# A change to a kernel

A Trainium2 kernel in Tile for eight cores. Each change is traced through the code before it is run; then its result is given, and at the end why.

## The inputs

From the reference program:

~~~python
kernel_name = 'mk_macaron_d1_jaxref_r4_a3cb0b'
~~~

The reference program's inputs, by name, type and shape, before any split over the cores:

~~~text
L0_attn_x: bfloat16 [2, 2048, 256]
L0_attn_Wq: bfloat16 [256, 256]
L0_attn_bq: bfloat16 [256]
L0_attn_Wk: bfloat16 [256, 1024]
L0_attn_bk: bfloat16 [1024]
L0_attn_Wv: bfloat16 [256, 1024]
L0_attn_bv: bfloat16 [1024]
L0_attn_Wo: bfloat16 [1024, 256]
L0_attn_bo: bfloat16 [256]
L0_attn_Wc: bfloat16 [16, 64]
L0_ffn_W_r: bfloat16 [256, 256]
L0_ffn_W_k: bfloat16 [256, 256]
L0_ffn_W_v: bfloat16 [256, 256]
L0_ffn_mu_r: bfloat16 [256]
L0_ffn_mu_k: bfloat16 [256]
~~~

## The kernel

This version passes the check below.

~~~python
import numpy as np
from concourse import bass, mybir
bf16 = mybir.dt.bfloat16
f32 = mybir.dt.float32
AF = mybir.ActivationFunctionType
OP = mybir.AluOpType
ALL = ("core_a", "core_b", "hbm")
G8 = [list(range(8))]
EPS = 1e-5
def input_shard_spec():
    return {
        "L0_attn_x": ("core_a", None, None),
        "L0_attn_Wq": (None, ALL),
        "L0_attn_bq": (ALL,),
        "L0_attn_Wk": (None, ALL),
        "L0_attn_bk": (ALL,),
        "L0_attn_Wv": (None, ALL),
        "L0_attn_bv": (ALL,),
    }
def _select_table():
    t = np.zeros((8, 32, 8), np.float32)
    for c in range(8):
        b, r = divmod(c, 4)
        for i in range(4):
            k = 4 * i + r - 1
            if k >= 0:
                t[c, k, i] = 1.0
                t[c, 8 * (k // 4) + 4 * b + k % 4, 4 + i] = 1.0
    return t
def kernel(tc, ins, outs):
    nc = tc.nc
    x = ins["L0_attn_x"]
    W = {k: ins["L0_ffn_W_" + k] for k in "rkv"}
    table = nc.inline_tensor(_select_table(), name="halo_select")
    from contextlib import ExitStack
    with ExitStack() as es:
        cst = es.enter_context(tc.sbuf_pool(name="cst", bufs=1))
        sm = es.enter_context(tc.sbuf_pool(name="sm", bufs=8))
        wk = es.enter_context(tc.sbuf_pool(name="wk", bufs=4))
        pp = es.enter_context(tc.sbuf_pool(name="pp", bufs=5))
        ps_o = es.enter_context(tc.psum_pool(name="ps_o", bufs=2))
        es_x = es.enter_context(ExitStack())
        ps_x = es_x.enter_context(tc.psum_pool(name="ps_x", bufs=5))
        es.enter_context(tc.manual_schedule(engines={mybir.EngineType.PE}))
        def const(shape, dt, name):
            return cst.tile(shape, dt, name=name)
        wld = {k: const([128, 2, 256], bf16, "wld_" + k) for k in "rkv"}
        xb = const([128, 4, 256], bf16, "xb")
        xh = const([16, 256], bf16, "xh")
        sel32 = const([32, 8], f32, "sel32")
        mu = const([128, 2, 2], bf16, "mu")
        wq = const([128, 2, 32], bf16, "wq")
        wcp = const([128, 128], bf16, "wcp")
        bqp = const([128, 1], bf16, "bqp")
        bk = const([128, 1], bf16, "bk")
        wkk = const([128, 2, 128], bf16, "wkk")
        wv = const([128, 2, 128], bf16, "wv")
        wo = const([128, 8, 256], bf16, "wo")
        bvp = const([128, 128], bf16, "bvp")
        bo = const([1, 256], bf16, "bo")
        one1 = const([1, 128], bf16, "one1")
        xa = [const([128, 8, 256], bf16, f"xa{i}") for i in range(4)]
        yr = [const([128, 8, 128], bf16, f"yr{i}") for i in range(4)]
        og = [const([128, 8, 256], bf16, f"og{i}") for i in range(4)]
        hal = const([32, 256], bf16, "hal")
        qT = [[const([128, 512], bf16, f"qT{b}{i}") for i in range(4)] for b in range(2)]
        kT = [[const([128, 512], bf16, f"kT{b}{i}") for i in range(4)] for b in range(2)]
        V = [[const([128, 4, 2, 65], bf16, f"v{b}{i}") for i in range(4)] for b in range(2)]
        ident = const([128, 128], bf16, "ident")
        mhalf = const([128, 4], f32, "mhalf")
        dummy = const([128, 1], f32, "dummy")
        wz = const([128, 512], bf16, "wz")
        nc.vector.memset(wz[:], 0.0)
        nc.vector.memset(ident[:], 1.0)
        nc.vector.memset(mhalf[:], -0.5)
        for b in range(2):
            for i in (1, 2, 3):
                nc.vector.memset(kT[b][i][:], 0.0)
        nc.scalar.dma_start(out=wld["k"][:], in_=W["k"].rearrange("(a p) c -> p a c", p=128))
        nc.gpsimd.dma_start(out=mu[:, 1, :], in_=ins["L0_ffn_mu_k"].rearrange("(a p) -> p a", p=128))
        nc.gpsimd.dma_start(out=mu[:, 0, :], in_=ins["L0_ffn_mu_r"].rearrange("(a p) -> p a", p=128))
        nc.scalar.dma_start(out=xh[:], in_=x[0].rearrange("(k p) f -> k p f", p=128)[:, 127, :])
        pid = nc.sync.partition_id()
        rr = nc.sync.snap(pid % 4) if hasattr(nc.sync, "snap") else pid % 4
        xv = x[0].rearrange("(i q p) f -> q p i f", i=4, q=4, p=128)
        nc.sync.dma_start(out=xb[:, 0, :], in_=xv[bass.ds(rr, 1), :, 0, :].rearrange("o p f -> (o p) f"))
        nc.sync.dma_start(out=sel32[:], in_=table[bass.ds(pid, 1), :, :].rearrange("o p f -> (o p) f"))
        nc.scalar.dma_start(out=wld["r"][:], in_=W["r"].rearrange("(a p) c -> p a c", p=128))
        nc.sync.dma_start(out=wld["v"][:], in_=W["v"].rearrange("(a p) c -> p a c", p=128))
        nc.sync.dma_start(out=xb[:, 1:4, :], in_=xv[bass.ds(rr, 1), :, 1:4, :].rearrange("o p i f -> (o p) i f"))
        warm_t = ps_x.tile([128, 512], f32, tag="warm", bufs=1, name="warm")
        def warm(n, cols=512, out=None):
            for _ in range(n):
                nc.tensor.matmul((warm_t[:] if out is None else out)[:, 0:cols], lhsT=wz[:, 0:128], rhs=wz[:, 0:cols], start=True, stop=True,
                                 skip_group_check=True)
        warm(8)
        nc.gpsimd.affine_select(out=ident[:], in_=ident[:], pattern=[[-1, 128]], compare_op=OP.is_equal,
                                fill=0.0, base=0, channel_multiplier=1)
        nc.gpsimd.memset(wcp[:], 0.0)
        nc.gpsimd.memset(bqp[:], 0.0)
        wcT = const([128, 144], bf16, "wcT")
        wko = const([128, 2, 144], bf16, "wko")
        nc.gpsimd.memset(wcT[:, 128:144], 0.0)
        nc.gpsimd.memset(wko[:, :, 128:144], 0.0)
        nc.gpsimd.memset(one1[:], 1.0)
        for b in range(2):
            for i in range(4):
                nc.gpsimd.memset(V[b][i][:, :, :, 64:65], 1.0)
        nc.scalar.activation(dummy[:], mhalf[:, 0:1], AF.Exp)
        nc.sync.dma_start(out=wkk[:], in_=ins["L0_attn_Wk"].rearrange("(a p) c -> p a c", p=128))
        nc.sync.dma_start(out=wcp[16:32, 0:64], in_=ins["L0_attn_Wc"][:, :])
        nc.sync.dma_start(out=wcp[80:96, 64:128], in_=ins["L0_attn_Wc"][:, :])
        nc.sync.dma_start(out=wq[:], in_=ins["L0_attn_Wq"].rearrange("(a p) c -> p a c", p=128))
        bq_ = ins["L0_attn_bq"].rearrange("(h p o) -> h p o", h=2, o=1)
        nc.sync.dma_start(out=bqp[0:16, :], in_=bq_[0])
        nc.sync.dma_start(out=bqp[64:80, :], in_=bq_[1])
        nc.sync.dma_start(out=bk[:], in_=ins["L0_attn_bk"].rearrange("(p o) -> p o", o=1))
        nc.sync.dma_start(out=wv[:], in_=ins["L0_attn_Wv"].rearrange("(a p) c -> p a c", p=128))
        nc.sync.dma_start(out=bvp[:], in_=ins["L0_attn_bv"][:].partition_broadcast(128))
        nc.sync.dma_start(out=wo[:], in_=ins["L0_attn_Wo"].rearrange("(a p) c -> p a c", p=128))
        nc.sync.dma_start(out=bo[:], in_=ins["L0_attn_bo"].rearrange("(o f) -> o f", o=1))
        cc = es.enter_context(tc.collective(
            replica_groups=G8, sems=16,
            shared_outs=[t[:] for t in xa + yr + og] + [hal[:]]))
        sems = list(cc.sems)
        def bcast(dst, src, **kw):
            s = sems.pop(0)
            inc = cc.remote_dma_broadcast_einops(dst, src, remote_sem=s, **kw)
            cc.wait_inc(s, inc, acquire=[dst])
        x_open = [True]
        clock = [0.0]
        there = {}
        def arrive(i):
            there[i] = clock[0] + 3.4
        early = [True]
        def psum(shape, dt, name):
            if x_open[0]:
                return ps_x.tile(shape, dt, tag="x", name=name)
            return ps_o.tile(shape, dt, tag="o", name=name)
        def copy_out(dst, src):
            if early[0]:
                nc.scalar.copy(dst, src)
            else:
                nc.vector.tensor_copy(dst, src)
        def ln_stats(src, n):
            st = sm.tile([n, 6], f32, name="st", tag="st")
            nc.vector.bn_stats(st[:], src)
            mv = sm.tile([n, 2], f32, name="mv", tag="mv")
            nc.vector.bn_aggr(mv[:], st[:])
            ve = sm.tile([n, 1], f32, name="ve", tag="ve")
            nc.vector.tensor_scalar(ve[:], mv[:, 1:2], EPS, None, op0=OP.add)
            rs = sm.tile([n, 1], f32, name="rs", tag="rs")
            nc.gpsimd.tensor_tensor(rs[:], ve[:], mhalf[:n, 0:1], op=OP.pow)
            return mv, rs
        def ln_apply(src, dst, st):
            nc.vector.tensor_scalar(dst, src, st[0][:, 0:1], st[1][:], op0=OP.subtract, op1=OP.mult)
        def transposed(src):
            pt = psum([128, 2, 128], bf16, "ptx")
            for ct in range(2):
                nc.tensor.transpose(pt[:, ct, :], src[:, ct * 128:(ct + 1) * 128], ident[:])
            return pt
        wT = {}
        def ffn(xt, resid, out, halo=None):
            pk = psum([128, 2, 128], f32, "pk")
            for s in range(2):
                if s == 1 and halo is not None:
                    halo()
                for jt in range(2):
                    for ct in range(2):
                        nc.tensor.matmul(pk[:, jt, :], lhsT=wT["k"][s][:, ct, jt * 128:(jt + 1) * 128],
                                         rhs=xt[:, ct, 1 - s:129 - s], start=(s == 0 and jt == 0 and ct == 0),
                                         stop=(s == 1 and ct == 1), skip_group_check=True)
            rk = wk.tile([128, 2, 128], bf16, name="rk", tag="rk")
            if early[0]:
                nc.scalar.activation(rk[:], pk[:], AF.Relu)
            else:
                nc.vector.tensor_scalar(rk[:], pk[:], 0.0, None, op0=OP.max)
            if not early[0]:
                yield 0.55, 0
            pr = psum([128, 256], f32, "pr")
            n = 0
            for s in range(2):
                for ct in range(2):
                    nc.tensor.matmul(pr[:], lhsT=xt[:, ct, 1 - s:129 - s], rhs=wT["r"][s][:, ct, :],
                                     start=(n == 0), stop=(n == 3))
                    n += 1
            if early[0]:
                yield 0.8
            k2 = wk.tile([128, 2, 128], bf16, name="k2", tag="k2")
            nc.vector.tensor_tensor(k2[:], rk[:], rk[:], op=OP.mult)
            th = wk.tile([128, 256], f32, name="th", tag="th")
            nc.scalar.activation(th[:], pr[:], AF.Tanh, scale=0.5)
            if not early[0]:
                yield 0.55, 1.0
            pv = psum([128, 256], f32, "pv")
            for jt in range(2):
                nc.tensor.matmul(pv[:], lhsT=k2[:, jt, :], rhs=wT["v"][:, jt, :], start=(jt == 0), stop=(jt == 1))
            if early[0]:
                yield 0.3
            u = wk.tile([128, 256], f32, name="u", tag="u")
            nc.vector.scalar_tensor_tensor(u[:], th[:], 1.0, pv[:], op0=OP.add, op1=OP.mult)
            nc.vector.tensor_tensor(out, u[:], resid, op=OP.add)
        xnh = const([16, 256], bf16, "xnh")
        xt1 = [const([128, 2, 129], bf16, f"xt1_{i}") for i in range(4)]
        x1 = [const([128, 256], f32, f"x1_{i}") for i in range(4)]
        def stage1(i):
            st = ln_stats(xb[:, i, :], 128)
            yield 0
            xn = wk.tile([128, 256], bf16, name="xn", tag="xn")
            ln_apply(xb[:, i, :], xn[:], st)
            pt = transposed(xn)
            if early[0]:
                yield 0.1
            copy_out(xt1[i][:, :, 1:129], pt[:])
            yield 0.1, 0.8
            yield from ffn(xt1[i], xb[:, i, :], x1[i][:])
            st = ln_stats(x1[i][:], 128)
            if early[0]:
                yield 0
            xn2 = wk.tile([128, 256], bf16, name="xn2", tag="xn")
            ln_apply(x1[i][:], xn2[:], st)
            if not early[0]:
                yield 0.3, 3.2, 1.9
            pt = transposed(xn2)
            if early[0]:
                yield 0.1
            xs = wk.tile([128, 2, 128], bf16, name="xs", tag="xs")
            copy_out(xs[:], pt[:])
            bcast(xa[i][:], xs[:].rearrange("p a t -> p (a t)"), repeat="R p f -> S p R f")
            arrive(i)
        sel = const([32, 8], bf16, "sel")
        muf = const([128, 2, 2], f32, "muf")
        omu = const([128, 2, 2], f32, "omu")
        wT["v"] = const([128, 2, 256], bf16, "wvT")
        for k in "kr":
            wT[k] = (const([128, 2, 256], bf16, f"w{k}T1"), const([128, 2, 256], bf16, f"w{k}T2"))
        def weight_t(k):
            pt = ps_x.tile([128, 2, 256], bf16, tag="x", name="pt")
            for ct in range(2):
                for dt_ in range(2):
                    nc.tensor.transpose(pt[:, ct, dt_ * 128:(dt_ + 1) * 128],
                                        wld[k][:, dt_, ct * 128:(ct + 1) * 128], ident[:])
            return pt
        s1 = [stage1(i) for i in range(4)]
        sth = ln_stats(xh[:], 16)
        nc.vector.tensor_copy(muf[:, 1, :], mu[:, 1, :])
        nc.vector.tensor_scalar(omu[:, 1, :], mu[:, 1, :], -1.0, 1.0, op0=OP.mult, op1=OP.add)
        ptk = weight_t("k")
        for s, m_ in ((0, muf), (1, omu)):
            for ct in range(2):
                nc.scalar.activation(wT["k"][s][:, ct, :], ptk[:, ct, :], AF.Copy, scale=m_[:, 1, ct:ct + 1])
        warm(1)
        next(s1[0])
        ln_apply(xh[:], xnh[:], sth)
        nc.vector.tensor_copy(sel[:], sel32[:])
        nc.vector.tensor_copy(muf[:, 0, :], mu[:, 0, :])
        nc.vector.tensor_scalar(omu[:, 0, :], mu[:, 0, :], -1.0, 1.0, op0=OP.mult, op1=OP.add)
        ptr = weight_t("r")
        for ct in range(2):
            nc.scalar.activation(wT["r"][1][:, ct, :], ptr[:, ct, :], AF.Copy, scale=omu[:, 0, ct:ct + 1])
        ph = ps_x.tile([128, 2, 4], f32, tag="x", name="ph")
        for ct in range(2):
            nc.tensor.matmul(ph[:, ct, :], lhsT=xnh[:, ct * 128:(ct + 1) * 128], rhs=sel[0:16, 0:4],
                             start=True, stop=True)
        next(s1[0])
        for i in range(4):
            nc.vector.tensor_copy(xt1[i][:, :, 0:1], ph[:, :, i:i + 1])
        ptv = weight_t("v")
        next(s1[0])
        warm(2, 256)
        nc.vector.tensor_tensor(wT["r"][0][:], ptr[:], muf[:, 0, :].unsqueeze(2).to_broadcast([128, 2, 256]), op=OP.mult)
        nc.scalar.mul(wT["v"][:], ptv[:], 0.25)
        next(s1[1])
        next(s1[0])
        next(s1[0])
        wkT = const([128, 2, 128], bf16, "wkT")
        wcomb = const([128, 2, 128], bf16, "wcomb")
        bcomb = const([128, 1], f32, "bcomb")
        bkc = const([128, 1], f32, "bkc")
        def prep_q():
            pq = psum([128, 3, 128], bf16, "pq")
            for ct in range(2):
                nc.tensor.transpose(pq[:, ct, :], wkk[:, ct, :], ident[:])
            nc.tensor.transpose(pq[:, 2, :], wcp[:], ident[:])
            nc.scalar.copy(wkT[:], pq[:, 0:2, :])
            nc.scalar.copy(wcT[:, 0:128], pq[:, 2, :])
            yield
            pw = psum([128, 2, 128], f32, "pw")
            for ct in range(2):
                nc.tensor.matmul(pw[:, ct, :], lhsT=wkT[:, ct, :], rhs=wcT[:, 0:128], start=True, stop=True)
            nc.scalar.copy(wko[:, :, 0:128], pw[:])
            pb = psum([128, 2], f32, "pb")
            for s_ in range(2):
                nc.tensor.matmul(pb[:, s_:s_ + 1], lhsT=wcT[:, 16 * s_:16 * s_ + 128], rhs=bk[:], start=True, stop=True)
            nc.gpsimd.tensor_copy(wcomb[:], wko[:, :, 0:128])
            nc.gpsimd.tensor_copy(wcomb[:].rearrange("p a (h d) -> p a h d", h=2)[:, :, :, 0:16],
                                  wq[:].rearrange("p a (h d) -> p a h d", h=2))
            nc.scalar.activation(bcomb[:], pb[:, 0:1], AF.Identity, bias=bqp[:])
            nc.scalar.copy(bkc[:], pb[:, 1:2])
        Y = [const([128, 8, 128], bf16, f"Y{i}") for i in range(4)]
        rec = const([128, 2, 8, 4], f32, "rec")
        def project(b, i):
            if not x_open[0]:
                while i not in there:
                    yield 0, 0.5
                if there[i] > clock[0]:
                    yield 0, there[i] - clock[0]
            xv_ = xa[i][:].rearrange("p r (a t) -> p a r t", a=2)
            p_ = psum([128, 512], f32, "pqk")
            for ct in range(2):
                nc.tensor.matmul(p_[:], lhsT=wcomb[:, ct, :], rhs=xv_[:, ct, 4 * b:4 * b + 4, :],
                                 start=(ct == 0), stop=(ct == 1))
            nc.vector.tensor_scalar(qT[b][i][:], p_[:], bcomb[:], None, op0=OP.add)
            if i == 0:
                p_ = psum([128, 512], f32, "pk0")
                for ct in range(2):
                    nc.tensor.matmul(p_[:], lhsT=wko[:, ct, 16:144], rhs=xv_[:, ct, 4 * b:4 * b + 4, :],
                                     start=(ct == 0), stop=(ct == 1))
                nc.scalar.activation(kT[b][i][:], p_[:], AF.Identity, bias=bkc[:])
                yield 1.06, 0
            else:
                for h in range(2):
                    nc.sync.dma_start(out=kT[b][i][64 * h:64 * h + 16, :], in_=qT[b][i][64 * h + 16:64 * h + 32, :])
                yield 0.55, 0, 0.7
            p_ = psum([128, 4, 128], f32, "pvv")
            for q in range(4):
                for ct in range(2):
                    nc.tensor.matmul(p_[:, q, :], lhsT=xv_[:, ct, 4 * b + q, :], rhs=wv[:, ct, :],
                                     start=(ct == 0), stop=(ct == 1))
            nc.vector.tensor_tensor(V[b][i][:, :, :, 0:64], p_[:].rearrange("p q (h l) -> p q h l", h=2),
                                    bvp[:].rearrange("p (h l) -> p h l", h=2).unsqueeze(1).to_broadcast([128, 4, 2, 64]),
                                    op=OP.add)
            yield 0.55, 0, 0.6
        def out_proj(po, yT, kts=range(8)):
            for kt in kts:
                nc.tensor.matmul(po[:], lhsT=yT[:, kt, :], rhs=wo[:, kt, :], start=(kt == 0), stop=False)
            if kts[-1] == 7:
                nc.tensor.matmul(po[:], lhsT=one1[:], rhs=bo[:], start=False, stop=True)
        def finalize(i):
            tail = i == 3
            yT = wk.tile([128, 8, 128], bf16, name="yT", tag="yT")
            if tail:
                pts = [psum([128, 4, 128], bf16, "pty") for _ in range(2)]
                for z in range(2):
                    for kt in range(4):
                        nc.tensor.transpose(pts[z][:, kt, :], yr[i][:, 4 * z + kt, :], ident[:])
                nc.scalar.copy(yT[:, 0:4, :], pts[0][:])
                nc.vector.tensor_copy(yT[:, 4:8, :], pts[1][:])
                warm(3, 256, tail_t)
            else:
                for z in range(2):
                    if z:
                        yield 0.35, 0.3
                    pt = psum([128, 4, 128], bf16, "pty")
                    for kt in range(4):
                        nc.tensor.transpose(pt[:, kt, :], yr[i][:, 4 * z + kt, :], ident[:])
                    nc.vector.tensor_copy(yT[:, 4 * z:4 * z + 4, :], pt[:])
            yield 0.35, 0.9
            po = psum([128, 256], f32, "po")
            if tail:
                out_proj(po, yT)
            else:
                for z in range(3):
                    if z:
                        yield 0.45, 0, 0, True
                    out_proj(po, yT, [(0, 1, 2), (3, 4, 5), (6, 7)][z])
            x2 = wk.tile([128, 256], f32, name="x2", tag="x2")
            nc.vector.tensor_tensor(x2[:], po[:], x1[i][:], op=OP.add)
            st = ln_stats(x2[:], 128)
            xn3 = wk.tile([128, 256], bf16, name="xn3", tag="xn3")
            ln_apply(x2[:], xn3[:], st)
            if tail:
                warm(10, 256, tail_t)
            bcast(hal[8 * i:8 * i + 8, :], xn3[127:128, :], repeat="R p f -> S (R p) f")
            yield 0.45, 3.4, 1.7
            pt = transposed(xn3)
            xt = wk.tile([128, 2, 129], bf16, name="xt3", tag="xt3")
            copy_out(xt[:, :, 1:129], pt[:])
            if tail:
                warm(2, 256, tail_t)
            yield 0.2, 1.5
            def halo():
                ph = psum([128, 2, 1], f32, "ph3")
                n = 8 * (i + 1)
                for ct in range(2):
                    nc.tensor.matmul(ph[:, ct, :], lhsT=hal[0:n, ct * 128:(ct + 1) * 128],
                                     rhs=sel[0:n, 4 + i:5 + i], start=True, stop=True)
                nc.vector.tensor_copy(xt[:, :, 0:1], ph[:])
            ob = wk.tile([128, 256], bf16, name="ob", tag="ob")
            if not tail:
                halo()
                yield 0.05, 0.6
            yield from ffn(xt, x2[:], ob[:], halo=halo if tail else None)
            bcast(og[i][:], ob[:], repeat="R p f -> S p R f")
            for b in range(2):
                (nc.scalar if tail and b else nc.sync).dma_start(out=outs[0][b, 512 * i:512 * i + 512, :].rearrange("(r p) f -> p r f", p=128),
                                  in_=og[i][:, 4 * b:4 * b + 4, :])
        steps = [(b, g, p) for i in range(4) for b in range(2) for g in (2 * i, 2 * i + 1)
                 for p in [g] + list(range(g))]
        S_t, P_t, acc_t = {}, {}, {}
        def qk(t):
            b, g, p = steps[t]
            S = S_t[t] = ps_s.tile([128, 2, 512], f32, tag="S", name="S")
            for kt in range(2):
                d = 128 if (p == g and kt == 1) else 0
                ki, kq = divmod(2 * p + kt, 4)
                for h in range(2):
                    hs = slice(64 * h, 64 * h + 64)
                    nc.tensor.matmul(S[:, h, 256 * kt:256 * kt + 256 - d],
                                     lhsT=kT[b][ki][hs, kq * 128:(kq + 1) * 128],
                                     rhs=qT[b][g // 2][hs, 256 * (g % 2) + d:256 * (g % 2) + 256],
                                     start=True, stop=True)
        def softexp(t):
            b, g, p = steps[t]
            S = S_t.pop(t)
            P = P_t[t] = pp.tile([128, 2, 512], bf16, tag="P", name="P")
            n = 384 if p == g else 512
            nc.scalar.activation(P[:, :, 0:n], S[:, :, 0:n], AF.Exp, scale=0.125)
            if p == g:
                for kt in range(2):
                    nc.gpsimd.affine_select(out=P[:, :, 256 * kt:256 * kt + 128], in_=P[:, :, 256 * kt:256 * kt + 128],
                                            pattern=[[0, 2], [1, 128]], compare_op=OP.is_ge, fill=0.0,
                                            base=0, channel_multiplier=-1)
        units = [(b, g) for i in range(4) for b in range(2) for g in (2 * i, 2 * i + 1)]
        whole = set(units[:4] + units[-1:])
        def av(t):
            b, g, p = steps[t]
            P = P_t.pop(t)
            first, last = p == g, p == (g - 1 if g else 0)
            full = (b, g) in whole
            if first:
                z0 = units.index((b, g)) % 2
                acc_t[(b, g)] = [ps_a.tile([128, 2, 2, 65], f32, tag=f"acc{z}", name=f"acc{z}")
                                 for z in ([z0] if full else [0, 1])]
            acc = acc_t[(b, g)]
            for kt in range(2):
                ki, kq = divmod(2 * p + kt, 4)
                for h in range(2):
                    for qb in range(2):
                        if first and kt == 1 and qb == 0:
                            continue
                        col = 256 * kt + 128 * qb - (128 if first and kt == 1 else 0)
                        for z in range(len(acc)):
                            zs = slice(0, 128) if full else slice(64 * z, 64 * z + 64)
                            nc.tensor.matmul(acc[z][:, h, qb, :], lhsT=P[zs, h, col:col + 128],
                                             rhs=V[b][ki][zs, kq, h, :],
                                             start=(first and kt == 0 and h == 0 and qb == 0),
                                             stop=(last and kt == 1), skip_group_check=True)
            if last:
                if full:
                    u = acc[0]
                else:
                    lo = wk.tile([128, 2, 2, 65], f32, name="lo", tag="lo")
                    nc.vector.tensor_copy(lo[:], acc[0][:])
                    u = wk.tile([128, 2, 2, 65], f32, name="su", tag="su")
                    nc.vector.tensor_tensor(u[:], lo[:], acc[1][:], op=OP.add)
                rc = rec[:, b, g, :].rearrange("p (h q) -> p h q", h=2)
                nc.vector.reciprocal(rc, u[:, :, :, 64])
                i = g // 2
                s0 = 4 * b + 2 * (g % 2)
                nc.vector.tensor_tensor(
                    Y[i][:, s0:s0 + 2, :].rearrange("p q (h l) -> p h q l", h=2), u[:, :, :, 0:64],
                    rc.unsqueeze(3).to_broadcast([128, 2, 2, 64]), op=OP.mult)
        def hop(task):
            for c in task:
                return c
            return None
        def drain(task):
            for _ in task:
                pass
        pq_ = prep_q()
        hop(pq_)
        hop(s1[1])
        hop(s1[1])
        hop(s1[0])
        drain(pq_)
        hop(s1[1])
        hop(s1[2])
        hop(s1[0])
        hop(s1[0])
        hop(s1[1])
        hop(s1[1])
        hop(s1[2])
        hop(s1[2])
        hop(s1[2])
        warm(4, 256)
        proj = {(b, i): project(b, i) for i in range(4) for b in range(2)}
        hop(proj[(0, 0)])
        hop(s1[2])
        hop(s1[1])
        hop(s1[1])
        hop(s1[2])
        hop(s1[3])
        warm(3, 256)
        es_x.close()
        x_open[0] = False
        ps_s = es.enter_context(tc.psum_pool(name="ps_s", bufs=2))
        ps_a = es.enter_context(tc.psum_pool(name="ps_a", bufs=1))
        qk(0)
        softexp(0)
        class Task:
            def __init__(self, gen, due, ready=0.0):
                self.gen, self.due, self.ready = gen, due, ready
        first_step = {}
        for t, (b, g, p) in enumerate(steps):
            first_step.setdefault((b, g // 2), t)
        tasks = [Task(proj[(b, i)], first_step[(b, i)] - 5) for i in range(1, 4) for b in range(2)]
        tasks += [Task(s1[i], first_step[(0, i)] - 10) for i in (2, 3)]
        tasks.sort(key=lambda k: k.due)
        act_end = [0.0, 0.0]
        sends, starts = {}, {}
        def run(task):
            c = hop(task.gen)
            if c is None:
                tasks.remove(task)
                return
            cost, wait, dve, hold = c + (0, 0.5, False)[len(c) - 1:] if isinstance(c, tuple) else (c, 0, 0.5, False)
            alone[0] = task if hold else None
            clock[0] += cost
            vec[0] = max(vec[0], clock[0]) + dve
            task.ready = clock[0] + wait
        def background(t):
            switch = 0.22
            while True:
                for task in [alone[0]] if alone[0] else tasks:
                    if task.ready <= clock[0] and (clock[0] < act_end[1] and vec[0] < clock[0] + 0.7 or task.due - t < 8 and clock[0] < act_end[1] + 0.3):
                        clock[0] += switch
                        switch = 0.0
                        run(task)
                        break
                else:
                    return
        held = []
        vec = [0.0]
        alone = [None]
        for t in range(len(steps)):
            b, g, p = steps[t]
            if t + 1 < len(steps):
                b1, g1, p1 = steps[t + 1]
                if p1 == g1 and g1 % 2 == 0:
                    while alone[0]:
                        run(alone[0])
                    drain(s1[g1 // 2])
                    drain(proj[(b1, g1 // 2)])
                clock[0] = max(clock[0], act_end[0])
                qk(t + 1)
                clock[0] += 0.33
            if t:
                softexp(t)
            if t == 0:
                hop(proj[(0, 0)])
                hop(proj[(1, 0)])
                clock[0] += 1.6
            if t == 1:
                clock[0] -= 0.4
            if t == 2:
                hop(proj[(1, 0)])
                early[0] = False
                hop(s1[2])
                hop(s1[3])
                clock[0] += 1.2
            act_end = [act_end[1], max(act_end[1], clock[0] - 0.33) + (0.69 if p == g else 0.91)]
            for i in sends.pop(t, ()):
                bcast(yr[i][:], Y[i][:], rearrange="R p S f -> S p R f")
                tasks.append(Task(finalize(i), 1000 + i, clock[0] + 2.6))
            if t:
                hold = steps[t - 1][1] == steps[t - 1][2] and steps[t - 1][:2] not in whole
                if hold and t > 1:
                    background(t)
                for a_ in held + ([] if hold else [t - 1]):
                    clock[0] = max(clock[0], act_end[0] + 0.2)
                    av(a_)
                    clock[0] += 0.27
                    ub, ug, up = steps[a_]
                    if up == max(ug - 1, 0):
                        vec[0] = max(vec[0], clock[0]) + (0.45 if (ub, ug) in whole else 1.1)
                held = [t - 1] if hold else []
                bb, gg, pp_ = steps[t - 1]
                if bb == 1 and gg % 2 == 1 and pp_ == gg - 1 and gg < 7:
                    sends[t + 2] = [gg // 2]
                if not hold and t > 1:
                    background(t)
        av(len(steps) - 1)
        bcast(yr[3][:], Y[3][:], rearrange="R p S f -> S p R f")
        tasks.sort(key=lambda k: k.due)
        for task in tasks:
            drain(task.gen)
        tail_t = ps_s.tile([128, 2, 512], f32, tag="S", name="tail_t")[:, 0, :]
        warm(10, 256, tail_t)
        early_tail = True
        drain(finalize(3))
~~~

## The check

Each version is built for the chip and then run in the instruction-level simulator with its race detector on. The run must end, and the outputs must be finite and agree with the reference within bounds. A version can fail by a data race, a semaphore race, a deadlock, NaN or inf, wrong values, a read of memory that it has not written, or a refusal by the build. The simulator fills memory that was never written with NaN and refuses most reads of bytes that still belong to an earlier tile. Tile gives a tile its slot at its first write; tiles of one tag take their slots in the order in which the code first writes them, while other ready work may be reordered; a deadlock over slots is found when the kernel is built. The race detector takes semaphore waits and drains, with what follows from them, as order. Queue order serves between TensorE's matmuls and transposes, except in the row-tile case below; on another engine it does not order a compute instruction's write after an earlier compute instruction's read, whatever the distance. It also counts as data races, when nothing orders them, two engines on one PSUM bank and 32-partition quadrant, reads included; two matmuls from different row tiles of one tiling mode into one bank and quadrant; and two Pool instructions in which different Q7 cores both read or both write the same 16 partitions, the cores being counted from each operand's start partition. A wait on an engine's compute instruction covers its earlier compute instructions. Most reads of SBUF or PSUM bytes last written under another tensor's name are refused, padding included.

## Change 1, to the kernel above

~~~diff
--- before.py
+++ after.py
@@ -15,7 +15,6 @@
         "L0_attn_Wk": (None, ALL),
         "L0_attn_bk": (ALL,),
         "L0_attn_Wv": (None, ALL),
-        "L0_attn_bv": (ALL,),
     }
 def _select_table():
     t = np.zeros((8, 32, 8), np.float32)
@@ -56,8 +55,9 @@
         wkk = const([128, 2, 128], bf16, "wkk")
         wv = const([128, 2, 128], bf16, "wv")
         wo = const([128, 8, 256], bf16, "wo")
-        bvp = const([128, 128], bf16, "bvp")
+        bvc = const([128, 8], bf16, "bvc")
         bo = const([1, 256], bf16, "bo")
+        bo2 = const([1, 256], bf16, "bo2")
         one1 = const([1, 128], bf16, "one1")
         xa = [const([128, 8, 256], bf16, f"xa{i}") for i in range(4)]
         yr = [const([128, 8, 128], bf16, f"yr{i}") for i in range(4)]
@@ -116,7 +116,7 @@
         nc.sync.dma_start(out=bqp[64:80, :], in_=bq_[1])
         nc.sync.dma_start(out=bk[:], in_=ins["L0_attn_bk"].rearrange("(p o) -> p o", o=1))
         nc.sync.dma_start(out=wv[:], in_=ins["L0_attn_Wv"].rearrange("(a p) c -> p a c", p=128))
-        nc.sync.dma_start(out=bvp[:], in_=ins["L0_attn_bv"][:].partition_broadcast(128))
+        nc.sync.dma_start(out=bvc[:], in_=ins["L0_attn_bv"].rearrange("(a p) -> p a", p=128))
         nc.sync.dma_start(out=wo[:], in_=ins["L0_attn_Wo"].rearrange("(a p) c -> p a c", p=128))
         nc.sync.dma_start(out=bo[:], in_=ins["L0_attn_bo"].rearrange("(o f) -> o f", o=1))
         cc = es.enter_context(tc.collective(
@@ -319,23 +319,31 @@
                 nc.scalar.activation(kT[b][i][:], p_[:], AF.Identity, bias=bkc[:])
                 yield 1.06, 0
             else:
-                for h in range(2):
-                    nc.sync.dma_start(out=kT[b][i][64 * h:64 * h + 16, :], in_=qT[b][i][64 * h + 16:64 * h + 32, :])
+                nc.sync.dma_start(out=kT[b][i][0:80, :], in_=qT[b][i][16:96, :])
                 yield 0.55, 0, 0.7
             p_ = psum([128, 4, 128], f32, "pvv")
             for q in range(4):
                 for ct in range(2):
                     nc.tensor.matmul(p_[:, q, :], lhsT=xv_[:, ct, 4 * b + q, :], rhs=wv[:, ct, :],
                                      start=(ct == 0), stop=(ct == 1))
-            nc.vector.tensor_tensor(V[b][i][:, :, :, 0:64], p_[:].rearrange("p q (h l) -> p q h l", h=2),
-                                    bvp[:].rearrange("p (h l) -> p h l", h=2).unsqueeze(1).to_broadcast([128, 4, 2, 64]),
-                                    op=OP.add)
+            (nc.scalar.copy if i == 0 else nc.vector.tensor_copy)(
+                V[b][i][:, :, :, 0:64], p_[:].rearrange("p q (h l) -> p q h l", h=2))
             yield 0.55, 0, 0.6
+        def fold_bv():
+            pb = psum([1, 256], f32, "pbo")
+            for kt in range(8):
+                nc.tensor.matmul(pb[:], lhsT=bvc[:, kt:kt + 1], rhs=wo[:, kt, :], start=(kt == 0), stop=(kt == 7))
+            bof = const([1, 256], f32, "bof")
+            nc.vector.tensor_tensor(bof[:], pb[:], bo[:], op=OP.add)
+            nc.gpsimd.tensor_copy(bo[:], bof[:])
+            nc.gpsimd.tensor_tensor(bo2[:], bof[:], bo[:], op=OP.subtract)
+            yield 1.1, 0
         def out_proj(po, yT, kts=range(8)):
             for kt in kts:
                 nc.tensor.matmul(po[:], lhsT=yT[:, kt, :], rhs=wo[:, kt, :], start=(kt == 0), stop=False)
             if kts[-1] == 7:
-                nc.tensor.matmul(po[:], lhsT=one1[:], rhs=bo[:], start=False, stop=True)
+                nc.tensor.matmul(po[:], lhsT=one1[:], rhs=bo[:], start=False, stop=False)
+                nc.tensor.matmul(po[:], lhsT=one1[:], rhs=bo2[:], start=False, stop=True)
         def finalize(i):
             tail = i == 3
             yT = wk.tile([128, 8, 128], bf16, name="yT", tag="yT")
@@ -505,7 +513,7 @@
         for t, (b, g, p) in enumerate(steps):
             first_step.setdefault((b, g // 2), t)
         tasks = [Task(proj[(b, i)], first_step[(b, i)] - 5) for i in range(1, 4) for b in range(2)]
-        tasks += [Task(s1[i], first_step[(0, i)] - 10) for i in (2, 3)]
+        tasks += [Task(s1[2], -100), Task(s1[3], first_step[(0, 3)] - 10), Task(fold_bv(), 40)]
         tasks.sort(key=lambda k: k.due)
         act_end = [0.0, 0.0]
         sends, starts = {}, {}
@@ -551,14 +559,6 @@
                 hop(proj[(0, 0)])
                 hop(proj[(1, 0)])
                 clock[0] += 1.6
-            if t == 1:
-                clock[0] -= 0.4
-            if t == 2:
-                hop(proj[(1, 0)])
-                early[0] = False
-                hop(s1[2])
-                hop(s1[3])
-                clock[0] += 1.2
             act_end = [act_end[1], max(act_end[1], clock[0] - 0.33) + (0.69 if p == g else 0.91)]
             for i in sends.pop(t, ()):
                 bcast(yr[i][:], Y[i][:], rearrange="R p S f -> S p R f")
@@ -575,6 +575,14 @@
                     if up == max(ug - 1, 0):
                         vec[0] = max(vec[0], clock[0]) + (0.45 if (ub, ug) in whole else 1.1)
                 held = [t - 1] if hold else []
+                if t == 1:
+                    hop(proj[(1, 0)])
+                    clock[0] += 0.55
+                if t == 2:
+                    hop(s1[2])
+                    hop(s1[3])
+                    early[0] = False
+                    clock[0] += 0.5
                 bb, gg, pp_ = steps[t - 1]
                 if bb == 1 and gg % 2 == 1 and pp_ == gg - 1 and gg < 7:
                     sends[t + 2] = [gg // 2]
~~~

### Trace

1. Hunks in diff order.
   - `L0_attn_bv` leaves the shard spec.
   - `bvp` [128,128] becomes `bvc` [128,8], and `bo2` [1,256] is new.
   - The bias DMA changes to `rearrange("(a p) -> p a", p=128)`.
   - The two kT DMAs become one, `kT[b][i][0:80, :]` from `qT[b][i][16:96, :]`.
   - The V evacuation becomes a plain copy, on ScalarE for i=0 and on VectorE otherwise.
   - `fold_bv` is new: a psum tile of tag "o", const `bof`, and rewrites of `bo` and `bo2`.
   - `out_proj` gains a second K=1 matmul.
   - The due of `s1[2]` becomes -100, and `Task(fold_bv(), 40)` is added.
   - The t==1 and t==2 blocks move behind `av`, and `early[0] = False` now follows the two s1 hops.

2. Bias algebra. Does dropping bv from V keep the result? V's column 64 stays 1.0, so `rc` normalises by the sum of P. A constant added to V would therefore emerge unchanged in Y. The output needs bv·Wo, with bv of 1024 entries. Without a shard entry the core holds all of bv, as it does for Wo. `bvc[p,a] = bv[128a+p]` matches `wo[p,a,:] = Wo[128a+p]`. The eight matmuls contract 128 partitions each and give [1,256], as required.

3. The bvc DMA: 8 elements per partition with a stride of 128. Both sides have 128 as outer dim, so at 2 bytes per descriptor each of 16 engines gets 64 plus the semaphore one, far below 65,535. No cast occurs, since the bias was loaded straight into bf16 before. Legal but slow.

4. The wider kT copy. Which rows arrive? wcomb columns give qT rows 0-15 q0, 16-31 k0, 32-63 zero, 64-79 q1, 80-95 k1, 96-127 zero. The zeros come from `nc.gpsimd.memset(wcp[:], 0.0)`, carried through wcT and wko, and from `bqp` zero in the bias.
   - kT 0-15 = k0, 16-47 = 0, 48-63 = q1, 64-79 = k1, and 80-127 stay at the memset zero.
   - Head 0 contracts rows 0:64. Row 48 multiplies q1 by qT row 48, which is 0, and rows 16-31 multiply k0 by 0.
   - Head 1 contracts 64:128: q1·k1, then k1·0.

   The foreign q1 rows are finite and meet exact zeros, so scores are unchanged.

5. V evacuation. The source is one PSUM tile and the destination SBUF bf16 columns 0:64; column 64 belongs to the gpsimd memset, so there is no overlap. ScalarE and VectorE may both read PSUM. Is V[1][0] written in time? At t=0, `hop(proj[(1, 0)])` meets `there[0]` = 3.4 above clock 0.33 and only yields. At t=1 the moved hop computes qT and kT. At t=2 steps[3] = (1,0,0), so `drain(proj[(b1, g1 // 2)])` writes V[1][0] before `qk(3)`, and `av(3)` comes at t=4. V[0][0] is written at t=0, ahead of `av(0)` at t=1.

6. fold_bv operands. `pb` is one partition in one bank; M=1 and N=256 are legal. `bof` reads one PSUM and one SBUF operand on VectorE. `bo` and `bo2` are written by GpSimd from SBUF only, so the GpSimd-PSUM ban in the Trainium skill's "PSUM — Partial Sum Buffer" is respected. All operands start at partition 0, so Q7 core 0 handles the same rows each time. The rewrite of `bo` after VectorE's read, and the read of the new `bo`, are tile dependencies that get semaphores. `bo2` holds the rounding residue, so bo+bo2 is nearly the f32 sum.

7. Is `bo2` possibly read before it is written? Readers are `out_proj` calls inside finalize; those of finalize(0) to finalize(2) have due 1000+i, appended at the list's end, and finalize(3) is drained after all tasks. In `background` the first disjunct does not depend on the task, and 1000 - t < 8 never holds for t up to 71. `fold_bv` has ready 0 and stands ahead, so it is chosen before any finalize. Its whole body precedes its only yield. The `alone[0]` path can hold only a finalize. If fold never ran in the loop, the final `tasks.sort(key=lambda k: k.due)` drains 40 before 1000. So the write precedes every read.

8. Second bias matmul: same lhsT `one1` at partition 0, same row tile as the first, accumulating without start, and stop on the last. Order between the two TensorE writes holds, and no other row tile is involved. Its sum adds bo2 once per output row, as intended.

9. Stage generators with the moved `early`. Before the loop `s1[2]` stands at the `yield 0` after the x1 statistics, and `s1[3]` at its first yield. At t=2, with early still True, `hop(s1[2])` applies the norm, skips `yield 0.3, 3.2, 1.9`, transposes and stops at `yield 0.1`. `hop(s1[3])` does ln_apply and the transposes and stops likewise. Only then is early False. `copy_out` later picks VectorE, and each remaining branch in ffn is taken consistently. No part is skipped or run twice.

10. Slots. Those two hops leave both "o" slots filled with readers not yet traced. Does that lock? Background(2) starts with `s1[2]` (due -100, ready 0), whose copy to `xs` frees one slot. `s1[3]` is due 32, behind proj(0,1) with due 1, so its copy may be traced after several "o" tiles. That copy into `xt1[3][:, :, 1:129]` needs only its transposes, which already precede on PE, and VectorE is not manually scheduled: `engines={mybir.EngineType.PE}`. It is ready work that can move ahead, and no later PE instruction feeds it. No cycle follows, whichever slot is taken.

11. Later "o" tiles. proj's pqk and pvv have their readers traced at once; the same holds for pk, pr and pv with early False. fold's `pb` is read in the next statement. A middle trip: t=19 drains `s1[2]` (already ended) and proj(0,2), for which `there[2]` was set at t=2, so the `while i not in there` loop exits. At t=41 `drain(s1[3])` precedes `drain(proj[(b1, g1 // 2)])`. So proj(0,3) also terminates.

12. Collectives. Broadcasts remain 4 xa, 4 yr, 4 hal and 4 og, which is 16 against `sems=16`. The host-side clocks do not depend on the core, so all cores take the same order. xa[2] is sent earlier than before, and each buffer, or 8-row slice of `hal`, is still written once.

13. PSUM stays at 4 banks of S, 2 acc and 2 "o". SBUF grows by about 1.3 KiB. The first and last steps of `av` and `sends` are untouched.

14. Weighing: no certain fault was met. The riskiest new access is the q1 rows landing in kT 48:64, closed by the zero qT rows from `nc.gpsimd.memset(wcp[:], 0.0)`. Next is the late reader of s1[3]'s transposes, closed by VectorE being outside the manual schedule. The forecast is a pass, with leftover doubt on slot scheduling.

Verdict before the run: it passes the check (chance of passing: 82 in 100).

### Result

The version passed the check.

## Why change 1 passed

A near version read memory that it had not written, or went out of bounds:

~~~text
concourse.bass_interp.WorkerFailure: Worker process crashed during simulation: 2 (exit code 1), 4 (exit code 1), 7 (exit code 1)
Worker 2 raised ValueError: qT01_146: access pattern [[32768, 2], [1, 8192]] at element offset 8192, with 2-byte elements, spans bytes [0, 16384) of each partition, counted from the tensor's first byte there, but the tensor's bytes there are [0, 1024). On trn2 a run past the end does not wrap into the next partition: it lands on whatever is allocated after the tensor in the same one. Keep the access inside the tensor, or allocate one tensor that covers the whole range
(The other workers' errors are in this exception's `raised`, and on stderr.)
~~~

From that version to this one:

~~~diff
--- before.py
+++ after.py
@@ -320,6 +320,5 @@
                 yield 1.06, 0
             else:
-                nc.sync.dma_start(out=kT[b][i][:].rearrange("(h p) f -> h p f", h=2)[:, 0:16, :],
-                                  in_=qT[b][i][:].rearrange("(h p) f -> h p f", h=2)[:, 16:32, :])
+                nc.sync.dma_start(out=kT[b][i][0:80, :], in_=qT[b][i][16:96, :])
                 yield 0.55, 0, 0.7
             p_ = psum([128, 4, 128], f32, "pvv")
~~~

The easiest place to break is the copy of the k rows out of `qT` into `kT`, now a single DMA.

The near version wrote its source as `rearrange("(h p) f -> h p f", h=2)[:, 16:32, :]`. That puts h in dim 0, with a step of 64 rows of 512 elements, which is 32768. It merges 16 rows into a run of 8192 elements starting at 16 × 512 = 8192. These are the message's `[[32768, 2], [1, 8192]]` and its offset.

The message states that a run past the row does not wrap, and the Trainium skill's DMA page agrees and adds that partitions come from dim 0 only. So 16384 bytes are asked of a 1024-byte row.

The passing line, `kT[b][i][0:80, :]` from `qT[b][i][16:96, :]`, steps dim 0 by one row and keeps each run at 512 elements.

Its price is 48 extra rows, and the code makes them harmless. `kT` rows 16-47 receive zero rows. Rows 48-63 receive q1, but head 0 multiplies them by `qT` rows 48-63. Those are zero because `nc.gpsimd.memset(wcp[:], 0.0)` and `nc.gpsimd.memset(bqp[:], 0.0)` leave the columns and the bias empty. Rows 64-79 get k1, and rows 80-127 keep the memset.

The simulator pass settles nothing about the chip.

The trace in hindsight. The forecast was right. Step 4 decided it: recounted, `kT` 0-15 is k0, 16-47 zero, 48-63 q1 against zero `qT` rows, and 64-79 k1. It checked the values but did not ask how the copy's pattern steps over partitions, which is where the near version broke; the plain slice satisfies that.



Step 10 rested partly on the scheduler moving ready VectorE work ahead. The pass settles that slot doubt for this build, and steps 7 and 9 as well, for the simulator only. Step 2 inferred a full bv from the missing shard entry, and the matching values support it.

To carry over. When two partition-block DMAs are merged into one, check that only dim 0 steps over partitions and each run stays inside the row; if a wider slice carries extra rows, check that all of them are written and finite, and that each one that is read is zero or meets an exact zero.
